# A change to a kernel

A Trainium2 kernel in raw Bass. Each change is traced through the code before it is run; then its result is given, and at the end why.

## The inputs

From the reference program:

~~~python
kernel_name = 'mk_vit_tower_d1_tok_img768_r4_be7ed4'
~~~

The reference program's inputs, by name, type and shape:

~~~text
x: float32 [64, 224, 224, 3]
L0_tok_W: float32 [768, 192]
L0_tok_b: float32 [192]
L0_attn_Wq: float32 [192, 192]
L0_attn_Wk: float32 [192, 192]
L0_attn_Wv: float32 [192, 192]
L0_attn_Wproj: float32 [192, 192]
L0_ffn_Wr: float32 [192, 8]
L0_ffn_w1: float32 [8, 192, 768]
L0_ffn_w3: float32 [8, 192, 768]
L0_ffn_w2: float32 [8, 768, 192]
L0_ffn_s1: float32 [192, 768]
L0_ffn_s3: float32 [192, 768]
L0_ffn_s2: float32 [768, 192]
~~~

## The kernel

This version passes the check below. Parts that the changes do not touch are left out, as marked.

~~~python
from contextlib import ExitStack
import numpy as np
import concourse.bass as bass
from concourse import mybir
ALU = mybir.AluOpType
ACT = mybir.ActivationFunctionType
AX = mybir.AxisListType
F32 = mybir.dt.float32
F16 = mybir.dt.float16
U32 = mybir.dt.uint32
I32 = mybir.dt.int32
B, GRID, PATCH = 64, 14, 16
S = GRID * GRID
N = B * S
D, NH, HD = 192, 12, 16
DP = PATCH * PATCH * 3
KP = DP // 128
TP = S // 2
UT = 4 * TP
UNITS = N // UT
TILES = N // TP
E, INNER = 8, 768
# ... lines 23 to 26 left out
KD = D // 2
HALF = UNITS // 2
EPS = 1e-5
VW = HD + 1
SCORE_SCALE = float(np.sqrt(2.0)) / 4.0
QK_SCALE = 2.0 ** 5
QW = 64
QR = 3 * HD + 1
# ... lines 35 to 40 stand in the diff
        self.base, self.n = 0, 0
    def step(self, ins, sem):
        self.n += 1
        ins.then_inc(sem, 1)
# ... lines 45 to 53 left out
TOK, YT, PROJ, LN1T, QK, VV, X2T, ROUTE, QKT = (
# ... lines 55 to 64 left out
NB = 2
PAIRS = 2 * NH // 2
LAG = 4
# ... lines 68 to 70 left out
XT = 126
XR = CAP // 8 - 3 * XT
XU = 3 * XT + XR
XUNITS = E * CAP // XU
SPARE = XU
def fills(kind, u, pos):
    def jobs(kind, before=99):
        return sum(1 for p in TURNS[kind] if p % NB == pos % NB and p < before)
    earlier = {"pro": (), "first": ("pro",), "mid": ("pro", "first"), "last": ("pro", "first"),
               "end": ("pro", "first", "last")}[kind]
    count = sum(jobs(k) for k in earlier) + jobs(kind, pos) + 1
    if kind == "mid":
        return count + (u - 1) * jobs("mid")
    return count + ((UNITS - 2) * jobs("mid") if kind in ("last", "end") else 0)
def root_number(kind, u, which):
    if kind in ("pro", "first"):
# ... lines 87 to 89 left out
    return kind in ("first", "mid", "last"), kind in ("pro", "first", "mid"), kind in ("mid", "last", "end")
def turns(eng, turn):
    turn("pro", -1, 0, 1)
    turn("first", 0, 0, 0)
    with eng.Fori(0, (UNITS - 2) // 2) as j:
        turn("mid", 2 * j + 1, j, 1)
        turn("mid", 2 * j + 2, j, 0)
    turn("last", UNITS - 1, (UNITS - 2) // 2, 1)
# ... lines 98 to 103 stand in the diff
    while ap.ndim < len(shape):
        ap = ap.unsqueeze(1)
    return ap.to_broadcast(shape)
# ... lines 107 to 116 left out
def attention(nc, dram, logits):
    with ExitStack() as ctx:
        def sb(name, shape, dt=F32):
            return ctx.enter_context(nc.sbuf_tensor(name, shape, dt))
        def sem(name):
# ... lines 122 to 164 stand in the diff
        consts_in, zeroed, zero_set = sem("consts_in"), sem("zeroed"), sem("zero_set")
# ... lines 166 to 184 stand in the diff
                prev = 1 - slot
# ... lines 186 to 205 stand in the diff
            act.wait_ge(zero_set, 1)
            for rows in (dram["x2"], dram["out"]):
                spare = rows[N:N + SPARE, :].rearrange("n d -> (n d)").rearrange("(p z) -> p z", p=128)
                act.dma_start(spare, zeros[:]).then_inc(zeroed, 16)
            act.dma_start(dram["table"].rearrange("(v s) c -> v (s c)", s=XU), dram["empty_table"]).then_inc(zeroed, 16)
            def turn(kind, u, prior, slot):
                prev = 1 - slot
                pairs, has_next, has_prev = parts_of(kind)
                def copy_out(pos, dst, rows, cols=UT):
                    act.wait_ge(full[pos % NB], fills(kind, u, pos))
                    nc.scalar.copy(dst, bank[pos % NB][0:rows, 0:cols]).then_inc(free[pos % NB], 1)
# ... lines 217 to 223 stand in the diff
                    pair = PAIRS * u + n
# ... lines 225 to 231 stand in the diff
                        if n < PAIRS - 1:
                            copy_scores(u, n + 1, kind == "first" and n < 3)
                        pair = PAIRS * u + n
                        act.wait_ge(copied_out, pair + 1)
                        if kind != "first" or n >= 4:
                            act.wait_ge(attended, pair - 3)
                        nc.scalar.activation(weights[:, n % 4], x_pair[:, n % 4], ACT.Gelu, scale=SCORE_SCALE)\
                          .then_inc(gelued, 1)
# ... lines 240 to 271 stand in the diff
                        for k, pos in enumerate(X2T):
                            copy_out(pos, x2_t[prev][:, k * UT:(k + 1) * UT], 128)
                    if n == 10 and has_next:
# ... lines 275 to 277 left out
                        nc.scalar.copy(h[prev][:], h_new[:]).then_inc(h_kept, 1)
                    if n == 10 and has_prev:
                        pos = ROUTE[0]
                        act.wait_ge(full[pos % NB], fills(kind, u, pos))
                        nc.scalar.copy(logits[:, bass.ds((u - 1) * 4 * E, 4 * E)], bank[pos % NB][0:TP, 0:4 * E])\
                          .then_inc(free[pos % NB], 1)
# ... lines 284 to 291 left out
        def _(dve):
            chain = Tally()
            def step(ins):
                chain.step(ins, vec)
# ... lines 296 to 308 stand in the diff
            nc.vector.memset(minus_half[:], -0.5).then_inc(presets, 1)
            dve.wait_ge(consts_in, 16 * len(constants))
            nc.vector.tensor_copy(ident16[:], ident[:]).then_inc(presets, 1)
            tables = rope[:].rearrange("p (a c f) -> p a c f", a=2, c=2)
            def spread_of(which, src):
# ... lines 314 to 317 left out
                dve.sem_inc(spacer, 1)
# ... lines 319 to 323 left out
            def norm(which, nth, src, dst, ready):
                dve.wait_ge(rstd_ready, nth)
                for t in range(4):
                    nc.vector.tensor_scalar(dst[:, t, :], src[:, t, :], moments[:, which, t, 0:1],
                                            rstd[:, which, t:t + 1], ALU.subtract, ALU.mult).then_inc(ready, 1)
            def multiply_x(u, n):
                dve.wait_ge(copied_out, PAIRS * u + n + 1)
                nc.vector.scalar_tensor_tensor(x_product[:, n % 2], x_pair[:, n % 4, 0], SCORE_SCALE / 2,
                                               x_pair[:, n % 4, 1], ALU.mult, ALU.mult).then_inc(multiplied_x, 1)
# ... lines 333 to 354 stand in the diff
                pairs, has_next, has_prev = parts_of(kind)
                def out_of(jobs):
                    for pos in jobs[-NB:]:
                        dve.wait_ge(free[pos % NB], fills(kind, u, pos))
                for n in range(PAIRS):
                    if pairs:
                        pair = PAIRS * u + n
                        if n < PAIRS - 1:
                            if kind != "first" or n >= 1:
                                dve.wait_ge(inverted, pair)
# ... lines 365 to 369 left out
                    if pairs:
                        dve.wait_ge(multiplied_x, pair + 1)
                        if kind != "first" or n >= 2:
                            dve.wait_ge(weighted, pair - 1)
                        nc.vector.reciprocal(recip[:, n % 2], x_product[:, n % 2]).then_inc(inverted, 1)
                        if n >= 1:
                            floor(u, n - 1)
                    if n == 0 and has_prev:
                        floor(u - 1, PAIRS - 1)
                    if n == 2 and has_prev:
# ... lines 380 to 386 stand in the diff
                    if n == 4 and has_next:
                        norm(0, root_number(kind, u, 0), h_new, normed, normed_ready)
                    if n == 5 and has_prev:
                        out_of(PROJ)
                        dve.wait_ge(h_kept, u)
                        step(nc.vector.tensor_tensor(h2[prev][:], h2[prev][:], h[prev][:], ALU.add))
                        spread_of(1, h2[prev])
# ... lines 394 to 400 stand in the diff
                            src = qk_raw[:, t, :].rearrange("p (h c f) -> p h c f", h=2 * NH, c=2)
                            if i == 0:
# ... lines 403 to 413 left out
                        dve.sem_inc(qk_rotated, 2)
                    if n in (8, 9) and has_next:
                        for t in range(2 * n - 16, 2 * n - 14):
# ... lines 417 to 420 left out
                            src = rotated[:, t].rearrange("p (a h) d -> p a h d", a=2)
                            nc.vector.tensor_tensor(lo, src, hi, ALU.subtract).then_inc(roped, 1)
                    if n == 10 and pairs:
                        outputs(u, 0)
                if has_next:
                    if pairs:
                        dve.wait_ge(inverted, PAIRS * u + PAIRS - 1)
# ... lines 428 to 434 left out
            chain.leave((UNITS - 2) // 2)
            turn("last", UNITS - 1, (UNITS - 2) // 2, 1)
# ... lines 437 to 443 stand in the diff
                nc.gpsimd.tensor_tensor(rstd[:, which, :], spread[:, which, :], minus_half[:], ALU.pow)\
                  .then_inc(rstd_ready, 1)
            def cross(u, n):
# ... lines 447 to 466 stand in the diff
                        root(1, root_number(kind, u, 1))
            turns(pool, turn)
# ... lines 469 to 475 stand in the diff
            route_w = w_route[:].rearrange("p (k n) -> p k n", k=2)
            def turn(kind, u, prior, slot):
                prev = 1 - slot
                pairs, has_next, has_prev = parts_of(kind)
                def room(pos):
                    before = fills(kind, u, pos) - 1
                    if kind != "pro" or before > 0:
                        pe.wait_ge(free[pos % NB], before)
                    return bank[pos % NB]
                def copied(jobs):
                    for pos in jobs[-NB:]:
                        pe.wait_ge(free[pos % NB], fills(kind, u, pos))
# ... lines 488 to 500 stand in the diff
                def transpose_qk(g):
# ... lines 502 to 528 stand in the diff
                    if n == 4 and has_prev:
                        pe.wait_ge(y_ready, 2 * u)
                        transposed(YT, y[:].rearrange("p t h d -> p t (h d)"))
                    if n == 5 and has_prev:
                        copied(YT)
# ... lines 534 to 540 stand in the diff
                        transposed(LN1T, normed)
                    if n in (6, 7) and has_next:
                        if n == 6:
# ... lines 544 to 562 stand in the diff
                        out = room(ROUTE[0])
                        x = x2_t[prev][:].rearrange("p (k t) -> p k t", k=2)
# ... lines 565 to 569 left out
                        last.then_inc(full[ROUTE[0] % NB], 1)
                    if n == 11 and has_next:
                        pe.wait_ge(roped, 4 * u + 8)
# ... lines 573 to 576 left out
                    scores("first" if kind == "pro" else "mid", u + 1, 0, qk_t[prev])
            def scores(kind, u, n, qk_t):
# ... lines 579 to 607 stand in the diff
    BITS = 30
    with ExitStack() as ctx:
        def sb(name, shape, dt=F32):
            return ctx.enter_context(nc.sbuf_tensor(name, shape, dt))
        def sem(name):
            return ctx.enter_context(nc.semaphore(name))
        full3 = [TP, TILES, E]
        probs, first, second, keep, key, scratch = (
# ... lines 616 to 620 left out
        before = sb("before", [TP, TP])
        ones = sb("ones", [TP, TP])
# ... lines 623 to 633 left out
        consts_in, enlarged, shifted, powered, vec, counted, totalled, marked, summed, spacer = map(sem, (
# ... lines 635 to 667 left out
        def _(pe):
# ... lines 669 to 672 left out
            for n in range(2):
                pe.wait_ge(marked, n + 1)
                src = (key, keep)[n][:].rearrange("p t e -> p (t e)").rearrange("p (c x) -> p c x", c=2)
# ... lines 676 to 776 left out
    def sb(name, shape, dt=F32):
        return ctx.enter_context(nc.sbuf_tensor(f"ffn_{name}", shape, dt))
# ... lines 779 to 788 left out
    def sb(name, shape, dt=F32):
        return ctx.enter_context(nc.sbuf_tensor(f"ffn_{name}", shape, dt))
# ... lines 791 to 804 left out
    for dst, src in zip(T.raw, ("w1", "w3", "w2")):
# ... lines 806 to 809 left out
def lower_parts(T, ws):
    near, far = (slice(0, 128), slice(0, INNER)), (slice(0, D - 128), slice(INNER, 2 * INNER))
    whole = (slice(0, 128), slice(0, MI * D))
    for n, parts in enumerate(((near, far), (near, far), (whole,))):
        for part in parts:
            yield T.raw[n][part], T.w_hi[ws][n][part], T.w_lo[ws][n][part], part is parts[-1]
def weights_lo(nc, T, ws):
    for raw, hi, lo, last in lower_parts(T, ws):
# ... lines 818 to 829 left out
def tensor_unit(nc, pe, T, g, ws, n):
    pe.wait_ge(T.tokens_lo, 2 * g + 6)
    for m in range(MI):
        pe.wait_ge(T.multiplied, MI * g + m + 1)
        near = slice(m * 128, (m + 1) * 128)
        far = slice(INNER + m * 128, INNER + (m + 1) * 128)
# ... lines 836 to 850 left out
        for c, (at, rows) in enumerate(tiles[n * per:(n + 1) * per]):
# ... lines 852 to 910 left out
def ffn(nc, dram, T, slot_of, entry):
    with ExitStack() as ctx:
        def sb(name, shape, dt=F32):
            return ctx.enter_context(nc.sbuf_tensor(name, shape, dt))
        def sem(name):
            return ctx.enter_context(nc.semaphore(name))
# ... lines 917 to 919 left out
        sums = [sb(f"sums{s}", [128, 4, D]) for s in range(2)]
        rows = [sb(f"tokens{s}", [128, 4, D]) for s in range(2)]
# ... lines 922 to 924 left out
        ident = sb("ident2", [128, 128])
        turned = [ctx.enter_context(nc.psum_tensor(f"turned{k}", [128, 512], F32)) for k in range(2)]
        xt_in, base_in, sums_out, dispatched, ids_in, rows_in, scattered = (
            [sem(f"{n}{s}") for s in range(2)] for n in (
                "xt_in", "base_in", "sums_out", "dispatched", "ids_in", "rows_in", "scattered"))
        ident_in, turned_full, ids_kept, spacer, load_spacer = map(sem, (
            "ident_in", "turned_full", "ids_kept", "pool_spacer", "load_spacer"))
        block = ctx.enter_context(nc.Block())
        def shared_rows(ap, g, tiles):
# ... lines 934 to 940 stand in the diff
                sp.sem_inc(load_spacer, 1)
                sp.dma_start(x_t[slot][:, :, 0:n], columns(dram["x2_t"], g * ST, n)).then_inc(xt_in[slot], 16)
                sp.wait_ge(T.out_used, 2 * g)
                sp.sem_inc(load_spacer, 1)
                sp.dma_start(base[slot][:, 0:len(tiles), :], shared_rows(dram["h2"], g, tiles))\
# ... lines 946 to 950 left out
            def load_ids(v, slot):
                for at, width in ((0, 3), (3, 1)):
                    part = dram["table"][bass.ds(v * XU + at * XT, width * (XT if at == 0 else XR)), :]
# ... lines 954 to 960 left out
            def routed(e, ws, v, half, i):
                if i == 0 and not closing(e, i, 0):
                    sp.wait_ge(T.weights_lo, 3 * e + 6)
                    sp.sem_inc(load_spacer, 1)
# ... lines 965 to 1024 left out
        def _(pe):
            pe.wait_ge(ident_in, 16)
            def turn(v, half, slot):
                pe.wait_ge(rows_in[slot], 64 * half + 64)
                for t, (at, height) in enumerate(ROUTED):
                    src = rows[slot][0:height, t, :]
                    eye = ident[0:height, 0:height]
# ... lines 1032 to 1110 left out
        def _(dve):
# ... lines 1112 to 1120 left out
            def add(g, half, slot, tiles):
# ... lines 1122 to 1157 left out
def build(nc, dram):
    with (nc.sbuf_tensor("slot_of", [TP, TILES * 2], U32) as slot_of,
          nc.sbuf_tensor("entry", [TP, TILES * 2 * 2], U32) as entry):
        with nc.sbuf_tensor("logits", [TP, TILES * E], F32) as logits:
            attention(nc, dram, logits)
            with ExitStack() as ctx:
                T = ffn_weights(ctx, nc)
                routing(nc, dram, logits, slot_of, entry, T)
                ffn(nc, dram, T, slot_of, entry)
# ... lines 1167 to 1175 stand in the diff
    return np.concatenate([w[:128], np.concatenate([w[128:], w[128:]])], 1)
def inner_rows(w):
    return np.ascontiguousarray(w.reshape(MI, 128, D).transpose(1, 0, 2).reshape(128, -1))
def layout(x, L0_tok_W, L0_tok_b, L0_attn_Wq, L0_attn_Wk, L0_attn_Wv, L0_attn_Wproj, L0_ffn_Wr, L0_ffn_w1, L0_ffn_w3,
# ... lines 1180 to 1184 left out
    empty = np.zeros((XUNITS + 2, XU, 2), np.uint32)
    empty[..., 0] = N + np.arange(XU)
    qkv = np.concatenate([L0_attn_Wq.T[:, split], L0_attn_Wk.T[:, split], L0_attn_Wv.T], 1)
# ... lines 1188 to 1204 stand in the diff
        "bits": np.tile(np.repeat(1 << np.arange(29, -1, -1, dtype=np.int32), E), (TP, 1)).astype(np.int32),
        "w1": np.concatenate([near_far(w) for w in (*L0_ffn_w1, L0_ffn_s1)]),
# ... lines 1207 to 1209 left out
def kernel(**inputs):
# ... lines 1211 to 1214 left out
    dram = {n: nc.dram_tensor("in_" + n, a.shape, mybir.dt.from_np(a.dtype), kind="ExternalInput").ap()
            for n, a in arrays.items()}
    for n, shape, dt in (("h2", (N, D), F32), ("x2", (N + SPARE, D), F32), ("x2_t", (2 * 128, N), F32),
                         ("table", ((XUNITS + 2) * XU, 2), U32)):
        dram[n] = nc.dram_tensor("dram_" + n, shape, dt, kind="Internal").ap()
    dram["out"] = nc.dram_tensor("out_rows", (N + SPARE, D), F32, kind="ExternalOutput").ap()
# ... lines 1221 to 1223 left out
~~~

## The check

Each version is built for the chip and then run in the instruction-level simulator with its race detector on. The run must end, and the outputs must be finite and agree with the reference within bounds. A version can fail by a data race, a semaphore race, a deadlock, NaN or inf, wrong values, a read of memory that it has not written, or a refusal by the build. The simulator fills memory that was never written with NaN and refuses most reads of bytes that still belong to an earlier tile. The race detector takes semaphore waits and drains, with what follows from them, as order. Queue order serves between TensorE's matmuls and transposes, except in the row-tile case below; on another engine it does not order a compute instruction's write after an earlier compute instruction's read, whatever the distance. It also counts as data races, when nothing orders them, two engines on one PSUM bank and 32-partition quadrant, reads included; two matmuls from different row tiles of one tiling mode into one bank and quadrant; and two Pool instructions in which different Q7 cores both read or both write the same 16 partitions, the cores being counted from each operand's start partition. A wait on an engine's compute instruction covers its earlier compute instructions. Most reads of SBUF or PSUM bytes last written under another tensor's name are refused, padding included.

## Change 1, to the kernel above

~~~diff
--- before.py
+++ after.py
@@ -35,6 +35,15 @@
 GUARD = 2.0 ** -14
 FLOOR = 3 * 2.0 ** -24
 assert CAP % UT == 0 and UNITS % 2 == 0
+NEAR = 128
+FAR = S - NEAR
+HELD = 64
+LAST = FAR - HELD
+PACKED = LAST + S
+MASKED = LAST + NEAR
+PAD = NEAR - FAR
+TILE_AT = (0, NEAR, S, S + NEAR)
+TILE_ROWS = (NEAR, FAR, NEAR, FAR)
 VECTOR_STEPS = 74
 class Tally:
     def __init__(self):
@@ -98,6 +107,13 @@
     turn("end", UNITS, (UNITS - 1) // 2, 0)
 def unit_rows(ap, u):
     return ap[bass.ds(u * UT, UT), :].rearrange("(t p) d -> p t d", p=TP)
+def image_rows(ap, u, b):
+    rows = ap[bass.ds(u * UT, UT), :].rearrange("(i r) d -> r i d", r=S)
+    return rows[0:NEAR] if b == 0 else rows[NEAR:S]
+def tile_rows(x, b):
+    return x[:].rearrange("p (i b) d -> p i b d", b=2)[0:TILE_ROWS[b], :, b, :]
+def wide(x, k, t):
+    return x[:, k * UT + TILE_AT[t]:k * UT + TILE_AT[t] + NEAR]
 def columns(x2_t, at, n):
     return x2_t.rearrange("(k p) n -> p k n", k=2)[:, :, bass.ds(at, n)]
 def over(ap, shape):
@@ -122,43 +138,44 @@
             return ctx.enter_context(nc.semaphore(name))
         def ps(name):
             return ctx.enter_context(nc.psum_tensor(name, [128, 512], F32))
-        patches = [sb(f"patches{s}", [128, KP * UT]) for s in range(2)]
+        patches = [sb(f"patches{s}", [128, KP * UT + PAD]) for s in range(2)]
         w_tok = sb("w_tok", [128, KP * D])
-        bias = sb("bias", [TP, D])
+        bias = sb("bias", [128, D])
         w_qkv = sb("w_qkv", [KD, 2 * 3 * D])
         w_proj = sb("w_proj", [KD, 2 * D])
         w_route = sb("w_route", [128, 2 * E])
-        rope = sb("rope", [TP, 2 * 2 * (HD // 2)])
-        ident = sb("ident", [TP, TP])
-        ident16 = sb("ident16", [TP, TP], F16)
-        causal = sb("causal", [TP, TP])
+        rope = sb("rope", [128, 2 * 2 * (HD // 2)])
+        ident = sb("ident", [128, 128])
+        ident16 = sb("ident16", [128, 128], F16)
+        causal = sb("causal", [128, MASKED])
         zeros = sb("zeros", [128, SPARE * D // 128])
-        h_new = sb("h_new", [TP, 4, D])
-        h = [sb(f"h{s}", [TP, 4, D]) for s in range(2)]
-        normed = sb("normed", [TP, 4, D])
-        normed_t = sb("normed_t", [KD, 2, UT])
-        qk_raw = sb("qk_raw", [TP, 4, 2 * D])
-        by_cos = [sb(f"by_cos{s}", [TP, 2 * NH, 2, HD // 2]) for s in range(2)]
-        by_sin = [sb(f"by_sin{s}", [TP, 2 * NH, 2, HD // 2]) for s in range(2)]
-        rotated = sb("rotated", [TP, 4, 2 * NH, HD])
-        qk = sb("qk", [TP, 4, 2, NH * QW + HD], F16)
-        qk_t = [sb(f"qk_t{s}", [128, 12, UT], F16) for s in range(2)]
-        v = [sb(f"v{s}", [TP, 4, NH, VW]) for s in range(2)]
-        x_pair = sb("x_pair", [TP, 4, 2, 3 * TP])
-        weights = sb("weights", [TP, 4, 2, 3 * TP])
-        x_product = sb("x_product", [TP, 2, 3 * TP])
-        recip = sb("recip", [TP, 2, 3 * TP])
-        den = sb("den", [TP, 2, 2 * NH])
-        y = sb("y", [TP, 4, NH, HD])
-        y_t = sb("y_t", [KD, 2, UT])
-        h2 = [sb(f"h2_{s}", [TP, 4, D]) for s in range(2)]
-        x2 = [sb(f"x2_{s}", [TP, 4, D]) for s in range(2)]
+        h_new = sb("h_new", [128, 4, D])
+        h = [sb(f"h{s}", [128, 4, D]) for s in range(2)]
+        normed = sb("normed", [128, 4, D])
+        normed_t = sb("normed_t", [KD, 2 * UT + PAD])
+        qk_raw = sb("qk_raw", [128, 4, 2 * D])
+        by_cos = [sb(f"by_cos{s}", [128, 2 * NH, 2, HD // 2]) for s in range(2)]
+        by_sin = [sb(f"by_sin{s}", [128, 2 * NH, 2, HD // 2]) for s in range(2)]
+        rotated = sb("rotated", [128, 4, 2 * NH, HD])
+        qk = sb("qk", [128, 4, 2, NH * QW + HD], F16)
+        qk_t = [sb(f"qk_t{s}", [128, 12 * UT + PAD], F16) for s in range(2)]
+        v = [sb(f"v{s}", [128, 4, NH, VW]) for s in range(2)]
+        v_held = [sb(f"v_held{s}", [128, 2, 2, NH * VW]) for s in range(2)]
+        x_pair = sb("x_pair", [128, 4, 2, PACKED])
+        weights = sb("weights", [128, 4, 2, PACKED])
+        x_product = sb("x_product", [128, 2, PACKED])
+        recip = sb("recip", [128, 2, PACKED])
+        den = sb("den", [128, 2, 2 * NH])
+        y = sb("y", [128, 4, NH, HD])
+        y_t = sb("y_t", [KD, 2 * UT + PAD])
+        h2 = [sb(f"h2_{s}", [128, 4, D]) for s in range(2)]
+        x2 = [sb(f"x2_{s}", [128, 4, D]) for s in range(2)]
         x2_t = [sb(f"x2_t{s}", [128, 2 * UT]) for s in range(2)]
-        stats = sb("stats", [TP, 2, 4, 6])
-        moments = sb("moments", [TP, 2, 4, 2])
-        spread = sb("spread", [TP, 2, 4])
-        rstd = sb("rstd", [TP, 2, 4])
-        minus_half = sb("minus_half", [TP, 4])
+        stats = sb("stats", [128, 2, 4, 6])
+        moments = sb("moments", [128, 2, 4, 2])
+        spread = sb("spread", [128, 2, 4])
+        rstd = sb("rstd", [128, 2, 4])
+        minus_half = sb("minus_half", [128, 4])
         bank = [ps(f"bank{b}") for b in range(NB)]
         score = [ctx.enter_context(nc.psum_tensor(f"score{b}", [128, 2, 512], F32)) for b in range(2)]
         y_sum = [ps(f"y_sum{b}") for b in range(2)]
@@ -166,19 +183,20 @@
         patches_in = [sem(f"patches_in{s}") for s in range(2)]
         full = [sem(f"bank_full{b}") for b in range(NB)]
         free = [sem(f"bank_free{b}") for b in range(NB)]
-        names = ("normed_ready roped scored copied_out gelued crossed multiplied_x inverted weighted floored masked attended "
+        names = ("normed_ready roped scored copied_out gelued crossed multiplied_x inverted weighted floored attended "
                  "y_ready qk_rotated qk_hi spread_ready rstd_ready x2_ready vector_steps presets spacer biased h_kept x2t_spacer")
-        (normed_ready, roped, scored, copied_out, gelued, crossed, multiplied_x, inverted, weighted, floored, masked, attended,
+        (normed_ready, roped, scored, copied_out, gelued, crossed, multiplied_x, inverted, weighted, floored, attended,
          y_ready, qk_rotated, qk_hi, spread_ready, rstd_ready, x2_ready, vec, presets, spacer, biased, h_kept, x2t_spacer) = (
              map(sem, names.split()))
         rows_out = [sem(f"rows_out{s}") for s in range(2)]
         x2t_out = [sem(f"x2t_out{s}") for s in range(2)]
+        held_in = [sem(f"held_in{s}") for s in range(2)]
         block = ctx.enter_context(nc.Block())
         constants = ((w_tok, "w_tok"), (bias, "bias"), (w_qkv, "w_qkv"), (w_proj, "w_proj"),
                      (w_route, "w_route"), (rope, "rope"), (ident, "ident"), (causal, "causal"))
         @block.sync
         def _(sp):
-            sp.dma_start(patches[0][:], dram["patches"][0:128, :]).then_inc(patches_in[0], 16)
+            sp.dma_start(patches[0][:, 0:KP * UT], dram["patches"][0:128, :]).then_inc(patches_in[0], 16)
             for dst, src in constants:
                 sp.dma_start(dst[:], dram[src]).then_inc(consts_in, 16)
             def turn(kind, u, prior, slot):
@@ -186,20 +204,34 @@
                 if kind in ("first", "mid"):
                     if kind == "mid":
                         sp.wait_ge(normed_ready, 4 * u)
-                    sp.dma_start(patches[prev][:], dram["patches"][bass.ds((u + 1) * 128, 128), :])\
+                    sp.dma_start(patches[prev][:, 0:KP * UT], dram["patches"][bass.ds((u + 1) * 128, 128), :])\
                       .then_inc(patches_in[prev], 16)
                 if kind in ("mid", "last", "end"):
                     sp.wait_ge(x2_ready, 4 * u)
-                    sp.dma_start(unit_rows(dram["h2"], u - 1), h2[prev][:]).then_inc(rows_out[prev], 16)
-                    sp.dma_start(unit_rows(dram["x2"], u - 1), x2[prev][:]).then_inc(rows_out[prev], 16)
+                    sp.sem_inc(x2t_spacer, 1)
+                    for b in range(2):
+                        sp.dma_start(image_rows(dram["h2"], u - 1, b), tile_rows(h2[prev], b)).then_inc(rows_out[prev], 16)
+                        sp.dma_start(image_rows(dram["x2"], u - 1, b), tile_rows(x2[prev], b)).then_inc(rows_out[prev], 16)
+                if kind in ("pro", "first", "mid"):
+                    if kind == "mid":
+                        sp.wait_ge(attended, PAIRS * u)
+                        sp.sem_inc(x2t_spacer, 1)
+                    for pos in VV:
+                        sp.wait_ge(free[pos % NB], fills(kind, u, pos))
+                        sp.sem_inc(x2t_spacer, 1)
+                    for b in range(2):
+                        held = v_held[prev][HELD * b:HELD * b + HELD, :, b, :]
+                        part = v[prev][0:HELD].rearrange("p (i b) h d -> p i b (h d)", b=2)[:, :, b, :]
+                        sp.dma_start(held, part).then_inc(held_in[prev], 16)
+                if kind in ("mid", "last", "end"):
                     for pos in X2T:
                         sp.wait_ge(free[pos % NB], fills(kind, u, pos))
-                    sp.sem_inc(x2t_spacer, 1)
+                        sp.sem_inc(x2t_spacer, 1)
                     sp.dma_start(columns(dram["x2_t"], (u - 1) * UT, UT), x2_t[prev][:].rearrange("p (k n) -> p k n", k=2))\
                       .then_inc(x2t_out[prev], 16)
             turns(sp, turn)
             for s in range(2):
-                sp.wait_ge(rows_out[s], 32 * (UNITS // 2 + 1))
+                sp.wait_ge(rows_out[s], 64 * (UNITS // 2 + 1))
                 sp.wait_ge(x2t_out[s], 16 * (UNITS // 2 + 1))
         @block.scalar
         def _(act):
@@ -217,7 +249,7 @@
                 def copy_out_qk(g):
                     pos = QKT[g]
                     act.wait_ge(full[pos % NB], fills(kind, u, pos))
-                    nc.scalar.copy(qk_t[prev][:, 2 * g:2 * g + 2, :],
+                    nc.scalar.copy(qk_t[prev][:, 2 * g * UT:(2 * g + 2) * UT].rearrange("p (g t) -> p g t", g=2),
                                    halfwords(bank[pos % NB])[:, 0:2 * UT].rearrange("p (g t) -> p g t", g=2))\
                       .then_inc(free[pos % NB], 1)
                 def copy_scores(u, n, opens):
@@ -225,7 +257,7 @@
                     act.wait_ge(scored, pair + 1)
                     if not opens:
                         act.wait_ge(weighted, pair - 3)
-                    nc.scalar.activation(x_pair[:, n % 4], score[n % 2][0:TP, :, 0:3 * TP], ACT.Copy,
+                    nc.scalar.activation(x_pair[:, n % 4], score[n % 2][:, :, 0:PACKED], ACT.Copy,
                                          scale=QK_SCALE ** -2).then_inc(copied_out, 1)
                 for n in range(PAIRS):
                     if pairs:
@@ -240,32 +272,34 @@
                     if n in (1, 3) and has_next:
                         if kind != "pro" and n == 1:
                             act.wait_ge(h_kept, u + 1)
-                        copy_out(TOK[n // 2], h_new[:, n - 1:n + 1, :].rearrange("p t d -> p (t d)"), TP, 2 * D)
+                        copy_out(TOK[n // 2], h_new[:, n - 1:n + 1, :].rearrange("p t d -> p (t d)"), 128, 2 * D)
                     if n == 4 and has_prev:
                         for k, pos in enumerate(YT):
-                            copy_out(pos, y_t[:, k, :], KD)
+                            copy_out(pos, y_t[:, k * UT:(k + 1) * UT], KD)
                     if n == 5 and has_prev:
-                        act.wait_ge(rows_out[prev], 32 * prior + 32)
+                        act.wait_ge(rows_out[prev], 64 * prior + 64)
                         for k, pos in enumerate(PROJ):
-                            copy_out(pos, h2[prev][:, 2 * k:2 * k + 2, :].rearrange("p t d -> p (t d)"), TP, 2 * D)
+                            copy_out(pos, h2[prev][:, 2 * k:2 * k + 2, :].rearrange("p t d -> p (t d)"), 128, 2 * D)
                     if n == 6 and has_next:
                         for k, pos in enumerate(LN1T):
-                            copy_out(pos, normed_t[:, k, :], KD)
+                            copy_out(pos, normed_t[:, k * UT:(k + 1) * UT], KD)
                     if n in (6, 7) and has_next:
                         for t in range(2 * n - 12, 2 * n - 10):
-                            copy_out(QK[t], qk_raw[:, t, :], TP, 2 * D)
+                            copy_out(QK[t], qk_raw[:, t, :], 128, 2 * D)
                         pos = VV[n - 6]
+                        if kind == "mid" and n == 6:
+                            act.wait_ge(held_in[prev], 32 * prior + 32)
                         act.wait_ge(full[pos % NB], fills(kind, u, pos))
                         for t in range(2):
                             last = nc.scalar.copy(v[prev][:, 2 * (n - 6) + t, :, 0:HD],
-                                                  bank[pos % NB][0:TP, t * D:(t + 1) * D]
+                                                  bank[pos % NB][:, t * D:(t + 1) * D]
                                                   .rearrange("p (h d) -> p h d", h=NH))
                         last.then_inc(free[pos % NB], 1)
                     if n in (8, 9) and has_next:
                         for t in range(2 * n - 16, 2 * n - 14):
                             act.wait_ge(qk_rotated, 4 * u + 5 + t)
                             for a, parts in ((0, slice(0, 3, 2)), (1, slice(0, 2))):
-                                src = rotated[:, t, a * NH:(a + 1) * NH, :].unsqueeze(2).to_broadcast([TP, NH, 2, HD])
+                                src = rotated[:, t, a * NH:(a + 1) * NH, :].unsqueeze(2).to_broadcast([128, NH, 2, HD])
                                 nc.scalar.copy(heads_of(qk[:, t], a)[:, :, parts, :], src).then_inc(qk_hi, 1)
                     if n == 9 and has_prev:
                         act.wait_ge(x2t_out[prev], 16 * prior + 16)
@@ -296,13 +330,19 @@
             def settle():
                 dve.wait_ge(vec, chain.value)
             for s in range(2):
-                dve.sem_inc(rows_out[s], 32)
+                dve.sem_inc(rows_out[s], 64)
                 dve.sem_inc(x2t_out[s], 16)
             nc.vector.memset(zeros[:], 0.0).then_inc(zero_set, 1)
             for s in range(2):
                 nc.vector.memset(v[s][:], 1.0).then_inc(presets, 1)
+                nc.vector.memset(v_held[s][:], 0.0).then_inc(presets, 1)
+                nc.vector.memset(patches[s][:, KP * UT:KP * UT + PAD], 0.0).then_inc(presets, 1)
+                nc.vector.memset(qk_t[s][:, 12 * UT:12 * UT + PAD], 1.0).then_inc(presets, 1)
+                nc.vector.memset(y_sum[s][:], 0.0).then_inc(presets, 1)
+            for x in (normed_t, y_t):
+                nc.vector.memset(x[:, 2 * UT:2 * UT + PAD], 0.0).then_inc(presets, 1)
             nc.vector.memset(qk[:], 0.0).then_inc(presets, 1)
-            dve.wait_ge(presets, 3)
+            dve.wait_ge(presets, 13)
             for t in range(4):
                 for a in range(2):
                     nc.vector.memset(heads_of(qk[:, t], a)[:, :, 3, 0:1], GUARD).then_inc(presets, 1)
@@ -333,22 +373,22 @@
             def weigh(u, n):
                 dve.wait_ge(crossed, PAIRS * u + n + 1)
                 dve.wait_ge(inverted, PAIRS * u + n + 1)
-                nc.vector.tensor_tensor(weights[:, n % 4], weights[:, n % 4], over(recip[:, n % 2], [TP, 2, 3 * TP]),
+                nc.vector.tensor_tensor(weights[:, n % 4], weights[:, n % 4], over(recip[:, n % 2], [128, 2, PACKED]),
                                         ALU.mult).then_inc(weighted, 1)
             def floor(u, n):
                 dve.wait_ge(weighted, PAIRS * u + n + 1)
-                diagonal = weights[:, n % 4, :, 0:TP]
-                nc.vector.scalar_tensor_tensor(diagonal, diagonal, FLOOR, over(causal[:], [TP, 2, TP]),
+                masked = weights[:, n % 4, :, 0:MASKED]
+                nc.vector.scalar_tensor_tensor(masked, masked, FLOOR, over(causal[:], [128, 2, MASKED]),
                                                ALU.max, ALU.mult).then_inc(floored, 1)
             def outputs(u, image):
-                sums = y_sum[image][0:TP, 0:2 * NH * VW].rearrange("p (h d) -> p h d", d=VW)
+                sums = y_sum[image][:, 0:2 * NH * VW].rearrange("p (h d) -> p h d", d=VW)
                 dve.wait_ge(attended, PAIRS * u + PAIRS // 2 * (image + 1))
                 step(nc.vector.tensor_scalar(den[:, 0, :], sums[:, :, HD], 1e-6, None, ALU.max))
                 settle()
                 step(nc.vector.reciprocal(den[:, 1, :], den[:, 0, :]))
                 settle()
                 out = y[:, 2 * image:2 * image + 2, :, :].rearrange("p t h d -> p (t h) d")
-                nc.vector.tensor_tensor(out, sums[:, :, 0:HD], den[:, 1, :].unsqueeze(2).to_broadcast([TP, 2 * NH, HD]),
+                nc.vector.tensor_tensor(out, sums[:, :, 0:HD], den[:, 1, :].unsqueeze(2).to_broadcast([128, 2 * NH, HD]),
                                         ALU.mult).then_inc(y_ready, 1)
             def turn(kind, u, prior, slot):
                 prev = 1 - slot
@@ -380,7 +420,7 @@
                         outputs(u - 1, 1)
                     if n == 3 and has_next:
                         out_of(TOK)
-                        nc.vector.tensor_tensor(h_new[:], h_new[:], over(bias[:], [TP, 4, D]), ALU.add)\
+                        nc.vector.tensor_tensor(h_new[:], h_new[:], over(bias[:], [128, 4, D]), ALU.add)\
                           .then_inc(biased, 1)
                         dve.wait_ge(biased, u + 2)
                         spread_of(0, h_new)
@@ -394,7 +434,7 @@
                     if n == 6 and has_prev:
                         norm(1, root_number(kind, u, 1), h2[prev], x2[prev], x2_ready)
                     if n in (6, 7) and has_next:
-                        shape = [TP, 2 * NH, 2, HD // 2]
+                        shape = [128, 2 * NH, 2, HD // 2]
                         for i in range(2):
                             t = 2 * (n - 6) + i
                             dve.wait_ge(free[QK[t] % NB], fills(kind, u, QK[t]))
@@ -437,7 +477,7 @@
             turn("end", UNITS, (UNITS - 1) // 2, 0)
         @block.gpsimd
         def _(pool):
-            pool.wait_ge(presets, 13)
+            pool.wait_ge(presets, 23)
             pool.wait_ge(consts_in, 16 * len(constants))
             def root(which, nth):
                 pool.wait_ge(spread_ready, nth)
@@ -447,20 +487,11 @@
                 pool.wait_ge(gelued, PAIRS * u + n + 1)
                 nc.gpsimd.tensor_tensor(weights[:, n % 4], weights[:, n % 4], x_pair[:, n % 4, ::-1], ALU.mult)\
                   .then_inc(crossed, 1)
-            def mask(u, n):
-                pool.wait_ge(weighted, PAIRS * u + n + 1)
-                diagonal = weights[:, n % 4, :, TP:2 * TP]
-                nc.gpsimd.tensor_tensor(diagonal, diagonal, over(causal[:], [TP, 2, TP]), ALU.mult)\
-                  .then_inc(masked, 1)
             def turn(kind, u, prior, slot):
                 pairs, has_next, has_prev = parts_of(kind)
                 for n in range(PAIRS):
                     if pairs:
                         cross(u, n)
-                    if n >= 1 and pairs:
-                        mask(u, n - 1)
-                    if n == 0 and has_prev:
-                        mask(u - 1, PAIRS - 1)
                     if n == 3 and has_next:
                         root(0, root_number(kind, u, 0))
                     if n == 5 and has_prev:
@@ -469,7 +500,7 @@
         @block.tensor
         def _(pe):
             pe.wait_ge(consts_in, 16 * len(constants))
-            pe.wait_ge(presets, 13)
+            pe.wait_ge(presets, 23)
             tok_w = w_tok[:].rearrange("p (k n) -> p k n", k=KP)
             qkv_w = w_qkv[:].rearrange("p (k n) -> p k n", k=2)
             proj_w = w_proj[:].rearrange("p (k n) -> p k n", k=2)
@@ -488,13 +519,13 @@
                 def transposed(jobs, src):
                     for k, pos in enumerate(jobs):
                         out = room(pos)
-                        for t in range(4):
-                            last = nc.tensor.transpose(out[0:KD, t * TP:(t + 1) * TP],
-                                                       src[:, t, k * KD:(k + 1) * KD], ident[:])
+                        for t, (at, rows) in enumerate(zip(TILE_AT, TILE_ROWS)):
+                            last = nc.tensor.transpose(out[0:KD, at:at + rows], src[0:rows, t, k * KD:(k + 1) * KD],
+                                                       ident[0:rows, 0:rows])
                         last.then_inc(full[pos % NB], 1)
-                def product(out, lhs, rhs, width):
+                def product(out, lhs, t, rhs, width):
                     for k in range(2):
-                        last = nc.tensor.matmul(out, lhs[:, k, :], rhs[:, k, 0:width], start=(k == 0), stop=(k == 1))
+                        last = nc.tensor.matmul(out, wide(lhs, k, t), rhs[:, k, 0:width], start=(k == 0), stop=(k == 1))
                     return last
                 def tile(x, t):
                     return x[:, :, t * TP:(t + 1) * TP]
@@ -502,27 +533,29 @@
                     pos = QKT[g]
                     out = halfwords(room(pos))
                     for i in range(2):
-                        for t in range(4):
+                        for t, (to, rows) in enumerate(zip(TILE_AT, TILE_ROWS)):
                             at = (2 * g + i) * 2 * QW
-                            src = qk[:, t].rearrange("p a x -> p (a x)")[:, at:at + 2 * QW]
-                            last = nc.tensor.transpose(out[:, i * UT + t * TP:i * UT + (t + 1) * TP], src, ident16[:])
+                            src = qk[0:rows, t].rearrange("p a x -> p (a x)")[:, at:at + 2 * QW]
+                            last = nc.tensor.transpose(out[:, i * UT + to:i * UT + to + rows], src,
+                                                       ident16[0:rows, 0:rows])
                     last.then_inc(full[pos % NB], 1)
                 for n in range(PAIRS):
                     if pairs:
                         if n < PAIRS - 1:
                             scores(kind, u, n + 1, qk_t[slot])
                         if n >= LAG:
-                            attend(kind, u, n - LAG, v[slot])
+                            if n == LAG:
+                                pe.wait_ge(held_in[slot], 32 if kind == "first" else 32 * (prior + 1 - slot) + 32)
+                            attend(kind, u, n - LAG, v[slot], v_held[slot])
                     if n < LAG and has_prev:
-                        attend("mid", u - 1, n - LAG + PAIRS, v[prev])
+                        attend("mid", u - 1, n - LAG + PAIRS, v[prev], v_held[prev])
                     if n < 4 and has_next:
                         if n == 0:
                             pe.wait_ge(patches_in[prev], 16 * (prior + 2) if kind == "mid" else 16)
-                        x = patches[prev][:].rearrange("p (k t) -> p k t", k=KP)
                         pos, at = TOK[n // 2], n % 2 * D
                         out = room(pos) if n % 2 == 0 else bank[pos % NB]
                         for i in range(KP):
-                            last = nc.tensor.matmul(out[0:TP, at:at + D], x[:, i, n * TP:(n + 1) * TP], tok_w[:, i, :],
+                            last = nc.tensor.matmul(out[:, at:at + D], wide(patches[prev], i, n), tok_w[:, i, :],
                                                     start=(i == 0), stop=(i == KP - 1))
                         if n % 2:
                             last.then_inc(full[pos % NB], 1)
@@ -534,7 +567,7 @@
                         for k, pos in enumerate(PROJ):
                             out = room(pos)
                             for c in range(2):
-                                last = product(out[0:TP, c * D:(c + 1) * D], tile(y_t, 2 * k + c), proj_w, D)
+                                last = product(out[:, c * D:(c + 1) * D], y_t, 2 * k + c, proj_w, D)
                             last.then_inc(full[pos % NB], 1)
                     if n == 6 and has_next:
                         pe.wait_ge(normed_ready, 4 * u + 8)
@@ -544,19 +577,18 @@
                             copied(LN1T)
                         for t in range(2 * n - 12, 2 * n - 10):
                             out = room(QK[t])
-                            product(out[0:TP, 0:2 * D], tile(normed_t, t), qkv_w, 2 * D).then_inc(full[QK[t] % NB], 1)
+                            product(out[:, 0:2 * D], normed_t, t, qkv_w, 2 * D).then_inc(full[QK[t] % NB], 1)
                         pos = VV[n - 6]
                         out = room(pos)
                         for c in range(2):
-                            last = product(out[0:TP, c * D:(c + 1) * D], tile(normed_t, 2 * (n - 6) + c),
-                                           qkv_w[:, :, 2 * D:3 * D], D)
+                            last = product(out[:, c * D:(c + 1) * D], normed_t, 2 * (n - 6) + c, qkv_w[:, :, 2 * D:3 * D], D)
                         last.then_inc(full[pos % NB], 1)
                     if n == 9 and has_prev:
                         pe.wait_ge(x2_ready, 4 * u)
                         for pos, turn_part in zip(X2T, (turn_near, turn_far)):
                             out = room(pos)
-                            for t in range(4):
-                                last = turn_part(nc, out[:, t * TP:(t + 1) * TP], x2[prev][:, t, :], ident[:])
+                            for t, (at, rows) in enumerate(zip(TILE_AT, TILE_ROWS)):
+                                last = turn_part(nc, out[:, at:at + rows], x2[prev][0:rows, t, :], ident[0:rows, 0:rows])
                             last.then_inc(full[pos % NB], 1)
                     if n == 10 and has_prev:
                         copied(X2T)
@@ -579,29 +611,37 @@
                 image, at = n // (PAIRS // 2), 2 * (n % (PAIRS // 2))
                 if kind != "first" or n >= 2:
                     pe.wait_ge(copied_out, PAIRS * u + n - 1)
-                for c, head in enumerate((at, at + 1)):
-                    p = QW * (head % 2)
-                    q = qk_t[p:p + QR, head // 2, 2 * image * TP:(2 * image + 2) * TP]
-                    k = qk_t[p:p + QR, NH // 2 + head // 2, 2 * image * TP:(2 * image + 2) * TP]
-                    out = score[n % 2][0:TP, c, :]
-                    near = out[:, 0:3 * TP].rearrange("p (c s) -> p c s", c=3)[:, 0:3:2, :]
-                    nc.tensor.matmul(near, k[:, 0:TP], q.rearrange("p (c s) -> p c s", c=2), start=True, stop=True)
-                    last = nc.tensor.matmul(out[:, TP:2 * TP], k[:, TP:2 * TP], q[:, TP:2 * TP], start=True,
-                                            stop=True)
+                first = image * S
+                for part in range(3):
+                    for c, head in enumerate((at, at + 1)):
+                        p = QW * (head % 2)
+                        out = score[n % 2][:, c, :]
+                        q = qk_t[p:p + QR, head // 2 * UT + first:]
+                        k = qk_t[p:p + QR, (NH // 2 + head // 2) * UT + first:]
+                        if part == 0:
+                            nc.tensor.matmul(out[:, LAST:PACKED], k[:, 0:NEAR], q[:, 0:S], start=True, stop=True)
+                        elif part == 1:
+                            nc.tensor.matmul(out[HELD:128, LAST:LAST + HELD], k[:, NEAR:NEAR + HELD],
+                                             q[:, NEAR:NEAR + HELD], start=True, stop=True)
+                        else:
+                            last = nc.tensor.matmul(out[:, 0:LAST], k[:, NEAR:2 * NEAR], q[:, NEAR + HELD:S], start=True,
+                                                    stop=True)
                 last.then_inc(scored, 1)
-            def attend(kind, u, n, v):
+            def attend(kind, u, n, v, held):
                 image, at = n // (PAIRS // 2), 2 * (n % (PAIRS // 2))
                 pe.wait_ge(floored, PAIRS * u + n + 1)
-                pe.wait_ge(masked, PAIRS * u + n + 1)
                 if at == 0 and kind != "first":
                     pe.wait_ge(y_ready, 2 * u + image - 1)
-                out = y_sum[image][0:TP, 0:2 * NH * VW].rearrange("p (t h d) -> p t h d", t=2, d=VW)
+                out = y_sum[image][:, 0:2 * NH * VW].rearrange("p (b h d) -> p b h d", b=2, d=VW)
                 for c, head in enumerate((at, at + 1)):
                     w = weights[:, n % 4, c]
-                    near, far = v[:, 2 * image, head, :], v[:, 2 * image + 1, head, :]
-                    nc.tensor.matmul(out[:, 0, head, :], w[:, 0:TP], near, start=True, stop=True)
-                    nc.tensor.matmul(out[:, 1, head, :], w[:, 2 * TP:3 * TP], near, start=True, stop=False)
-                    last = nc.tensor.matmul(out[:, 1, head, :], w[:, TP:2 * TP], far, start=False, stop=True)
+                    near, far = v[:, 2 * image, head, :], v[0:FAR, 2 * image + 1, head, :]
+                    both = held[:, image, :, head * VW:(head + 1) * VW]
+                    nc.tensor.matmul(out[0:HELD, :, head, :], w[:, LAST:LAST + HELD], both, start=True, stop=False)
+                    nc.tensor.matmul(out[HELD:128, 0, head, :], w[:, LAST + HELD:MASKED], near, start=True, stop=True)
+                    nc.tensor.matmul(out[0:HELD, 1, head, :], w[:, MASKED:MASKED + HELD], near, start=False, stop=True)
+                    nc.tensor.matmul(out[HELD:FAR, 1, head, :], w[:, MASKED + HELD:PACKED], near, start=True, stop=False)
+                    last = nc.tensor.matmul(out[HELD:FAR, 1, head, :], w[0:FAR, 0:LAST], far, start=False, stop=True)
                 last.then_inc(attended, 1)
             turns(pe, turn)
 def routing(nc, dram, logits, slot_of, entry, T):
@@ -934,7 +974,7 @@
             return ap[bass.ds(g * ST, columns_of(tiles)), :].rearrange("(t p) d -> p t d", p=128)
         @block.sync
         def _(sp):
-            sp.dma_start(ident[:], dram["ident128"]).then_inc(ident_in, 16)
+            sp.dma_start(ident[:], dram["ident"]).then_inc(ident_in, 16)
             def unit(g, half, slot, tiles):
                 n = columns_of(tiles)
                 sp.wait_ge(T.tokens_lo, 2 * g + 2)
@@ -1167,9 +1207,14 @@
 def rope_table():
     half = HD // 2
     freq = (np.float32(1.0) / np.power(np.float32(10000.0), np.arange(half, dtype=np.float32) / np.float32(half)))
-    angle = np.arange(S, dtype=np.float32)[:, None] * freq.astype(np.float32)[None, :]
+    angle = np.arange(2 * NEAR, dtype=np.float32)[:, None] * freq.astype(np.float32)[None, :]
     table = np.stack([np.cos(angle), np.sin(angle)], 1).astype(np.float32) * np.float32(QK_SCALE)
-    return np.ascontiguousarray(table.reshape(2, TP, 2, half).transpose(1, 0, 2, 3).reshape(TP, -1))
+    return np.ascontiguousarray(table.reshape(2, NEAR, 2, half).transpose(1, 0, 2, 3).reshape(NEAR, -1))
+def causal_mask():
+    last = np.arange(128)[:, None] <= HELD + np.arange(LAST)[None, :]
+    near = np.arange(128)[:, None] <= np.arange(NEAR)[None, :]
+    near[HELD:, 0:HELD] = near[0:HELD, 0:HELD]
+    return np.concatenate([last, near], 1).astype(np.float32)
 def halves(w):
     return np.ascontiguousarray(w.reshape(2, KD, -1).transpose(1, 0, 2).reshape(KD, -1))
 def near_far(w):
@@ -1188,17 +1233,16 @@
     return {
         "patches": np.ascontiguousarray(p.transpose(0, 2, 1, 3)).reshape(UNITS * 128, KP * UT),
         "w_tok": np.ascontiguousarray(L0_tok_W.reshape(KP, 128, D).transpose(1, 0, 2)).reshape(128, KP * D),
-        "bias": np.ascontiguousarray(np.broadcast_to(L0_tok_b, (TP, D))),
+        "bias": np.ascontiguousarray(np.broadcast_to(L0_tok_b, (128, D))),
         "w_qkv": halves(qkv),
         "w_proj": halves(np.ascontiguousarray(L0_attn_Wproj.T)),
         "w_route": near_far(L0_ffn_Wr),
         "rope": rope_table(),
-        "ident": np.eye(TP, dtype=np.float32),
-        "causal": np.triu(np.ones((TP, TP), np.float32)),
+        "ident": np.eye(128, dtype=np.float32),
+        "causal": causal_mask(),
         "before": np.triu(np.ones((TP, TP), np.float32), 1),
         "ones": np.ones((TP, TP), np.float32),
         "rank": np.tile(np.arange(E, 0, -1, dtype=np.float32), (TP, 1)),
-        "ident128": np.eye(128, dtype=np.float32),
         "entry": entry.reshape(TP, -1),
         "empty_table": empty.reshape(XUNITS + 2, -1),
         "base": np.tile(np.arange(E, dtype=np.float32) * CAP - SLOTS, (TP, 1)),
~~~

### Trace

1. The hunks, in order.
   - Constants: NEAR 128, FAR 68, HELD 64, LAST 4, PACKED 200, MASKED 132, PAD 60, TILE_AT (0,128,196,324).
   - Helpers `image_rows`, `tile_rows` and `wide`.
   - SBUF tiles go from 98 to 128 partitions. `patches`, `normed_t`, `y_t` and `qk_t` gain a 60-column pad, and `v_held` is new.
   - Semaphore `masked` goes and `held_in` comes.
   - SP: row stores become four DMAs of 16, and copies `v` -> `v_held` are added.
   - ACT: flat indices, 128 rows, a `held_in` wait, `rows_out` counted in 64.
   - DVE: more memsets, a wait for 13, and `floor` over 132 columns.
   - Pool: `mask` is removed and the wait becomes 23.
   - PE: 128/68 transposes, 128-wide products, three score parts, five attend matmuls.
   - Host: rope table, mask, and one 128 identity.

2. Presets. The old first three were two `v` and `qk`. Each slot now adds `v_held`, `patches` pad, `qk_t` pad and `y_sum` (8), and `normed_t` and `y_t` add 2. That is 13 at `dve.wait_ge(presets, 13)`. Eight GUARD memsets, `minus_half` and `ident16` give 23, matching both waits.

3. Bounds of `wide`. For patches at k=5, t=3: 1960+324+128 = 2412 = 2352+60. For `normed_t` at k=1: 392+452 = 844 = 784+60. For `qk_t`, group 11, image 1, keys end at 4312+196+256 = 4764 = 4704+60. Each fits exactly.
   - Are the extra columns written? At lower k they are the next block's columns, covered by the same DMA or by `copied(LN1T)` and `copied(YT)`, which wait for both copies. The final pads are memset, and PE waits for presets 23.

4. Space. Patches 19296, `qk_t` 19056, `qk` 12544, `x_pair` plus `weights` 12800, `v` plus `v_held` 13056. With the rest the attention tiles come to roughly 155 KiB-thousand bytes, well under 208 KiB. PSUM stays at 2+4+2 = 8 banks.

5. Packed scores. Part 0 writes near keys 0..127 against queries 0..195 at columns 4..199. Part 1 overwrites partitions 64..127, columns 4..67, with keys 128..191 against queries 128..191. The values lost are keys >=64 against queries <64, all causally dead. Part 2 writes columns 0..3 on 128 partitions, so `[:, :, 0:PACKED]` is fully written.
   - Could different row tiles hit one bank? `at` is even, so c=0 always has p=0 and bank c=0, and c=1 has p=64 and bank c=1. Each bank sees one row tile, and queue order settles the overlap of parts 0 and 1.

6. Mask. Columns 0..3 keep k <= 64+c, which is key 128+k <= query 192+c. Columns 4..131 hold the near triangle, with rows 64.., columns 0..63 copied from the top triangle for keys 128+. It matches the packing. FLOOR now also touches the far diagonal, a value near 2e-7, negligible.

7. Attend and the written bits. The Trainium skill's PSUM page says a starting matmul clears the whole bank on each quadrant it writes.
   - Matmul 1 (partitions 0..63, both b) clears quadrants 0,1. Matmul 2 (64..127, b=0) clears quadrants 2,3. Matmul 3 adds on 0..63, b=1, whose bits matmul 1 set and nothing cleared since. Matmul 4 starts on 64..67 and matmul 5 adds there.
   - Does matmul 1 mix halves? `held` has near tokens 0..63 on partitions 0..63 for b=0, tokens 128..191 on 64..127 for b=1, and zeros elsewhere. Columns 4..67 against it give exactly the two diagonal blocks.
   - Matmul 3 uses columns 132..195 (queries 128..191), matmul 4 columns 196..199, and matmul 5 `w[0:FAR, 0:LAST]` with 68 keys. Every causal pair is covered once.
   - `y_sum` rows 68..127 at b=1 are never written by PE, and DVE reads them. The memset to 0.0 supplies them: denominator 1e-6, result 0, finite.
   - Column starts 0 and 64 with widths 64 and 4 are legal, and all row tiles start at 0 with K 68 or 128. No matmul with stop=True addresses matmul 1's b=0 half; on hardware, the same page says, last_mm has no effect.

8. `held_in` counts. pro gives slot 0 32, first gives slot 1 32, mid u=1 makes slot 0 64, u=2 makes slot 1 64.
   - PE: u=0 waits 32; u=1 (slot 1, prior 0) 32; u=2 (slot 0, prior 0) 64; u=3 64; last u=31 (prior 15) 512 = 32*(1+15). All are reachable and need both DMAs.
   - ACT before overwriting `v[prev]`: u=1 waits 32, u=3 waits 64, so the earlier DMA has read it. n=7 follows on ACT.
   - Overwriting `v_held[prev]`: SP waits `attended, PAIRS * u`, the end of unit u-1. Later increments of that slot cannot arrive before PE's wait passes, since they need the attends behind it.
   - DMA reads `v` after `free` for both VV fills, which ACT posts after both copies. The memset of `v_held` precedes through presets -> PE -> full -> ACT -> free.

9. Does SP deadlock? In pro it waits for VV frees, which need only patches[0] and constants, both issued earlier. In mid it waits `x2_ready` (n=6), attended (n<4), VV (n=7), X2T (n=9); none needs a DMA still behind it, because PE's next `held_in` wait is in the next turn. No cycle.

10. Row stores. Four DMAs give 64; DVE seeds 64. u=1 waits 64, u=3 128, end (prior 15) 1024; the final wait is 64*17 = init plus 16 turns. Shapes are [128,2,192] and [68,2,192] on both sides, and junk rows 68..127 are not stored.

11. Removing `mask`. Its waits were `weighted` on Pool and `masked` in `attend`. `floored` comes from DVE after `weigh` on DVE, so columns 132..199 are covered too. ACT's reuse of `weights` waits `attended`, and of `x_pair` waits `weighted`, unaffected. Pool's `cross` still waits `gelued`.

12. Junk rows. Their tokens are a neighbour's or mixtures, finite. Could `x_product` be exactly zero? Pad keys are 1.0 and others are real keys with GUARD, so an exact zero is very unlikely. fp16 transposes use even offsets 0,128,196,324 and even counts, so word pairs land properly. ROUTE keeps 98-token tiles over `x2_t`, whose columns stay in token order.

13. `ident128` is gone; `ffn` loads `dram["ident"]`, now [128,128]. Whether another left-out line loads the old name cannot be seen. `rope_table` splits positions at 128, matching tiles b.

14. Weighing. No fault was found. The riskiest access is the added `v` -> `v_held` DMA, closed by the `attended`, `free` and `held_in` waits; next is the accumulation in quadrants 0,1 and 2, closed by the matmul order. The byte sum in step 4 is about 155 thousand bytes, not KiB. The forecast is a pass.

Verdict before the run: it passes the check (chance of passing: 83 in 100).

### Result

The version passed the check. It also gave the right result on a Trainium2 chip.

## Why change 1 passed

A near version produced NaN or inf:

~~~text
NonfiniteError: recip has 480 nonfinite elements, 0.9375%
~~~

From that version to this one:

~~~diff
--- before.py
+++ after.py
@@ -227,5 +227,5 @@
                     for pos in X2T:
                         sp.wait_ge(free[pos % NB], fills(kind, u, pos))
-                    sp.sem_inc(x2t_spacer, 1)
+                        sp.sem_inc(x2t_spacer, 1)
                     sp.dma_start(columns(dram["x2_t"], (u - 1) * UT, UT), x2_t[prev][:].rearrange("p (k n) -> p k n", k=2))\
                       .then_inc(x2t_out[prev], 16)
@@ -338,5 +338,5 @@
                 nc.vector.memset(v_held[s][:], 0.0).then_inc(presets, 1)
                 nc.vector.memset(patches[s][:, KP * UT:KP * UT + PAD], 0.0).then_inc(presets, 1)
-                nc.vector.memset(qk_t[s][:, 12 * UT:12 * UT + PAD], 0.0).then_inc(presets, 1)
+                nc.vector.memset(qk_t[s][:, 12 * UT:12 * UT + PAD], 1.0).then_inc(presets, 1)
                 nc.vector.memset(y_sum[s][:], 0.0).then_inc(presets, 1)
             for x in (normed_t, y_t):
~~~

The place most open to failure is the tail of `qk_t`. In `scores`, part 2 always takes 128 keys, `k[:, NEAR:2 * NEAR]`, while an image has only 68 beyond `NEAR`. For most pairs the other 60 columns hold real keys of the next image or group. For image 1, heads 10 and 11, they are columns 4704 to 4763, the pad. Its bytes come only from `memset(qk_t[s][:, 12 * UT:12 * UT + PAD], 1.0)`.

The near version wrote 0.0 there. A zero key gives a zero score for both heads, `multiply_x` gives an exact zero, and `reciprocal(recip[:, n % 2], x_product[:, n % 2])` gives inf in rows that no output uses. The message names `recip`, whose 128 x 2 x 200 = 51200 elements make 480 exactly 0.9375%. The rule comes from the code and the message: dead rows still pass through the reciprocal and must be nonzero.

One pair accounts for 60 keys x 4 queries = 240 elements. The message counts twice that: `weigh` reads the slot through `over(recip[:, n % 2], [128, 2, PACKED])`, once for each head. With 1.0 the score is a sum over the query's 49 rows, which is not exactly zero in this run; the code does not guarantee that for every input.

The trace in hindsight. The forecast was right. Step 12 decided it: "Could `x_product` be exactly zero?" is the very failure of the near version, and the 1.0 pad is what answers it. Step 3 had recounted the reach, 4764 columns. Step 12's "very unlikely" is an estimate about the data, not a proof, and step 14 ranked the `v` to `v_held` copy as riskiest, although the failure shown by a run lies in the pad value. Step 13 rested on left-out lines about `ident128`; the pass settles that doubt for the build. The pass also supports the `held_in` counts of step 8 and the order of the five matmuls in step 7.

To carry over. When tiles are widened so that a matmul also reads padding, follow the pad's value through every later operation, dead rows included: a zero that is harmless in a sum becomes inf in a reciprocal.
